# A change to a kernel

A Trainium2 kernel in raw Bass for eight cores. Each change is traced through the code before it is run; then its result is given, and at the end why.

## The inputs

From the reference program:

~~~python
kernel_name = 'mk_seq_postln_d1_jaxref_2048_b321e4'
~~~

The reference program's inputs, by name, type and shape, before any split over the cores:

~~~text
L0_attn_hidden_states: float32 [8, 2048, 2048]
L0_attn_q_a_w: float32 [1536, 2048]
L0_attn_q_a_ln_w: float32 [1536]
L0_attn_q_b_w: float32 [3072, 1536]
L0_attn_kv_a_w: float32 [576, 2048]
L0_attn_kv_a_ln_w: float32 [512]
L0_attn_kv_b_w: float32 [4096, 512]
L0_attn_o_w: float32 [2048, 2048]
L0_ffn_gate_w: float32 [5632, 2048]
L0_ffn_up_w: float32 [5632, 2048]
L0_ffn_down_w: float32 [2048, 5632]
L0_ffn_gate_s: float32 [5632]
L0_ffn_up_s: float32 [5632]
L0_ffn_down_s: float32 [2048]
~~~

## The kernel

This version passes the check below. Parts that the changes do not touch are left out, as marked.

~~~python
import numpy as np
from contextlib import ExitStack
import concourse.bass as bass
import concourse.mybir as mybir
from concourse.bass_utils import run_bass_kernel_spmd
F32 = mybir.dt.float32
BF16 = mybir.dt.bfloat16
AX = mybir.AxisListType.X
AF = mybir.ActivationFunctionType
ALU = mybir.AluOpType
D = 2048
H = 16
NOPE, ROPE, VD = 128, 64, 128
QHD = NOPE + ROPE
QL = 1536
LAT = 512
KVA = LAT + ROPE
INTER = 5632
EPS_RMS = 1e-6
EPS_LN = 1e-5
DC = D // 128
QLC = QL // 128
LATC = LAT // 128
IC = INTER // 128
HALF = IC // 2
NEG = -1.0e30
def after(eng, sem, count):
    if count > 0:
        eng.wait_ge(sem, count)
def open_sems(nc, es, names):
    return [es.enter_context(nc.semaphore(n)) for n in names.split()]
def latent(nc, io, T, S):
    NP = S // 512
    NX = 7
    NR = 3
    with ExitStack() as es:
        def sb(name, shape, dt=BF16):
            return es.enter_context(nc.sbuf_tensor(name, list(shape), dt))
        OX, Qp, c_fm, kpe_lo, cI, cMask = T["OX"], T["Qp"], T["c_fm"], T["kpe_lo"], T["cI"], T["cMask"]
        rqa = sb("rqa_fm", [128, QLC * S])
        qln, kln = T["qln_c"], T["kln_c"]
        qa_w = [OX[:, j * D:(j + 1) * D] for j in range(QLC)]
        kv_w = [OX[:, (QLC + j) * D:(QLC + j + 1) * D] for j in range(LATC)]
        pe_w = Qp[:, 0:DC * ROPE]
        x0 = DC * ROPE
        xq = [Qp[:, x0 + i * 2048:x0 + (i + 1) * 2048] for i in range(NX)]
        qbw = [sb(f"qbw{i}", [128, QL]) for i in range(NR)]
        cosf = sb("cosf", [128, S])
        sinf = sb("sinf", [128, S])
        cRotT = sb("cRotT", [128, 128])
        rot32 = sb("rot32", [128, 128], F32)
        ones = sb("ones32", [128, 128], F32)
        rbc = sb("rbc", [128, S], F32)
        kcos = sb("kcos", [64, 512], F32)
        ksin = sb("ksin", [64, 512], F32)
        kraw = sb("kraw", [128, 512], F32)
        accC = sb("accC", [128, 512], F32)
        accQ = sb("accQ", [128, 512], F32)
        sq = [sb(f"sq{i}", [128, 512], F32) for i in range(2)]
        rc = sb("rc", [128, 512], F32)
        P = [es.enter_context(nc.psum_tensor(f"pL{b}", [128, 512], F32)) for b in range(8)]
        pC, pK, pS, pQ = P[0:4], P[4], P[5], P[6:8]
        t1, t2 = sq, [accC, accQ]
        raw = [kraw[:].bitcast(BF16)[:, i * 512:(i + 1) * 512] for i in range(2)]
        w_in = open_sems(nc, es, " ".join(f"l_w{j}" for j in range(LATC + 1 + QLC)))
        x_in = open_sems(nc, es, " ".join(f"l_x{j}" for j in range(NX)))
        qb_in = open_sems(nc, es, " ".join(f"l_qb{j}" for j in range(NR)))
        (consts, casts, kc_in, init, xquad, c_mm, k_mm, q_mm, sumc_mm, rot_mm, sumq_mm, sqc, accc, sqq, accq, rqa_ok,
         msc, rootc, rc_ok, c_out, kraw_ok, kr1, kr2, kpe_ok, msq, rootq, rbc_ok, prod, q_out, raw_ok, qrot, r1, r2,
         r3) = open_sems(
            nc, es, "l_consts l_casts l_kc_in l_init l_xquad l_c_mm l_k_mm l_q_mm l_sumc_mm l_rot_mm l_sumq_mm l_sqc"
# ... lines 72 to 77 left out
        with nc.Block(no_gpsimd_drain=True) as blk:
            @blk.gpsimd
            def _(gp):
                def load_x(n):
                    m = n - NX
                    if m >= 0:
                        if m % 4 == 3:
                            gp.wait_ge(q_mm, QLC * (m // 4 + 1))
                        else:
                            gp.wait_ge(xquad, 3 * (m // 4) + m % 4 + 1)
                    gp.dma_start(out=xq[n % NX], in_=io["xq"][n]).then_inc(x_in[n % NX], 16)
                gp.dma_start(out=kv_w[0], in_=io["kva_t"][0]).then_inc(w_in[0], 16)
                for n in range(4):
                    load_x(n)
                for j in range(1, LATC):
                    gp.dma_start(out=kv_w[j], in_=io["kva_t"][j]).then_inc(w_in[j], 16)
                gp.dma_start(out=pe_w, in_=io["kpe_t"]).then_inc(w_in[LATC], 16)
                for j in range(QLC):
                    gp.dma_start(out=qa_w[j], in_=io["qa_t"][j]).then_inc(w_in[LATC + 1 + j], 16)
                for n in range(4, 7):
                    load_x(n)
                gp.dma_start(out=cI[:], in_=io["ident"]).then_inc(casts, 16)
                gp.dma_start(out=cMask[:], in_=io["mask"]).then_inc(casts, 16)
                gp.dma_start(out=cRotT[:], in_=io["rotT"]).then_inc(casts, 16)
                gp.dma_start(out=cosf[:], in_=io["cos_fm2"]).then_inc(casts, 16)
                gp.dma_start(out=sinf[:], in_=io["sin_fm2"]).then_inc(casts, 16)
                for n in range(7, 4 * NP):
                    load_x(n)
                for n, ch in enumerate(chunks):
                    after(gp, prod, NP * (n - NR + 1))
                    gp.dma_start(out=qbw[n % NR][:], in_=io["qb_t"][ch]).then_inc(qb_in[n % NR], 16)
            @blk.sync
            def _(sp):
                sp.dma_start(out=qln[:], in_=io["qaln_cols"]).then_inc(consts, 16)
                sp.dma_start(out=kln[:], in_=io["kvln_cols"]).then_inc(consts, 16)
                sp.dma_start(out=rot32[:], in_=io["rotT"]).then_inc(consts, 16)
                for t in range(NP):
                    after(sp, kpe_ok, t)
                    sp.dma_start(out=kcos[:], in_=io["cos_fm2"][0:64, t * 512:(t + 1) * 512]).then_inc(kc_in, 16)
                    sp.dma_start(out=ksin[:], in_=io["sin_fm2"][0:64, t * 512:(t + 1) * 512]).then_inc(kc_in, 16)
            @blk.tensor
            def _(pe):
                def group(t, ps, w, width, done, last=False):
                    for d in range(DC):
# ... lines 122 to 124 left out
                        mm = pe.matmul(ps, w[:, d * width:(d + 1) * width], xq[n % NX][:, (d % 4) * 512:(d % 4 + 1) * 512],
# ... lines 126 to 184 left out
            def _(act):
                act.wait_ge(consts, 48)
                for t in range(NP):
# ... lines 188 to 202 left out
                    for j in range(QLC):
# ... lines 204 to 218 left out
                        act.activation(rqa[:, j * S + t * 512:j * S + (t + 1) * 512], pQ[m % 2][:], AF.Copy,
                                       scale=qln[:, j:j + 1]).then_inc(rqa_ok, 1)
# ... lines 221 to 230 left out
            def _(dve):
# ... lines 232 to 278 left out
                def finish_rope(m):
                    _, ch, piece = items[m]
# ... lines 281 to 290 left out
                for m, (n, ch, piece) in enumerate(items):
                    tok = slice(piece * 512, (piece + 1) * 512)
                    if m == 0:
                        norm_q(NP - 1)
                        dve.wait_ge(rbc_ok, NP)
                    dve.wait_ge(prod, m + 1)
                    if ch < 16:
                        dve.tensor_mul(OX[:, ch * S + piece * 512:ch * S + (piece + 1) * 512], pC[m % 4][:],
                                       rbc[:, tok]).then_inc(q_out, 1)
                    else:
                        dve.wait_ge(raw_ok, pe_count(m) + 1)
                        dve.tensor_mul(t1[pe_count(m) % 2][:], pC[m % 4][:], cosf[:, tok]).then_inc(q_out, 1)
# ... lines 303 to 307 left out
def attention(nc, io, T, S):
    TC, NP = S // 128, S // 512
    NE, ND = 4, 4
    ROWS = H * TC
    with ExitStack() as es:
        def sb(name, shape, dt=BF16):
            return es.enter_context(nc.sbuf_tensor(name, list(shape), dt))
        def ps(name, shape):
            return es.enter_context(nc.psum_tensor(name, list(shape), F32))
        kfm = [sb(f"kfm{i}", [128, S]) for i in range(2)]
        vt = [sb(f"vt{i}", [128, TC * 256]) for i in range(2)]
        kw = [sb(f"kw{i}", [128, LAT]) for i in range(2)]
        vw = [sb(f"vw{i}", [128, LATC * 256]) for i in range(2)]
        E = [sb(f"E{i}", [128, S]) for i in range(NE)]
        PT = [sb(f"PT{i}", [128, TC * 512]) for i in range(2)]
        Dg = [sb(f"Dg{i}", [128, 128]) for i in range(ND)]
        stat = sb("astat", [128, 4 * 8], F32)
        pD = [ps(f"pD{i}", [128, 1024]) for i in range(3)]
        pM = [ps(f"pM{i}", [128, 512]) for i in range(2)]
        cI, cMask, c_fm, OX, Qp = T["cI"], T["cMask"], T["c_fm"], T["OX"], T["Qp"]
        kpe = [T["kpe_lo"], sb("kpe_hi", [128, S])]
        kw_in = open_sems(nc, es, "a_kw0 a_kw1")
        vw_in = open_sems(nc, es, "a_vw0 a_vw1")
        (score, mx, negmax, expd, summed, rsum, diag, turned, t_act, t_dve, kprod, k_out, vprod, v_out, pv, o_out,
         khi_in, khi_zero) = open_sems(
            nc, es, "a_score a_mx a_negmax a_expd a_summed a_rsum a_diag a_turned a_t_act a_t_dve a_kprod a_k_out"
# ... lines 334 to 339 left out
        def seg0(r):
            return (r // TC) * segs[TC] + segs[r % TC]
# ... lines 342 to 373 left out
        with nc.Block(no_gpsimd_drain=True) as blk:
            @blk.gpsimd
            def _(gp):
                def diagonal(r):
                    gp.wait_ge(rsum, r + 1)
                    if r >= ND:
                        gp.wait_ge(turned, gr0(r - ND + 1))
                    c0 = 8 * (r % 4)
                    gp.tensor_scalar_mul(Dg[r % ND][:], cI[:], stat[:, c0 + 5:c0 + 6]).then_inc(diag, 1)
                def load_weights(h):
                    after(gp, kprod, NP * (h - 1))
                    gp.dma_start(out=kw[h % 2][:], in_=io["kvbk_l"][h]).then_inc(kw_in[h % 2], 16)
                    if h % 2 == 0:
                        after(gp, vprod, 8 * (h // 2 - 1))
                        gp.dma_start(out=vw[(h // 2) % 2][:], in_=io["kvbv_p"][h // 2]).then_inc(vw_in[(h // 2) % 2], 16)
# ... lines 389 to 399 stand in the diff
                def take_bank(b):
                    if freed[b] is not None:
                        pe.wait_ge(*freed[b])
                    return b
                def keys(h, j):
                    b = take_bank(bank_of["k", h, j])
                    pe.wait_ge(kw_in[h % 2], 16 * (h // 2 + 1))
                    for l in range(LATC):
                        mm = pe.matmul(pM[b][:], kw[h % 2][:, l * 128:(l + 1) * 128],
                                       c_fm[:, l * S + j * 512:l * S + (j + 1) * 512],
                                       start=(l == 0), stop=(l == LATC - 1))
                    mm.then_inc(kprod, 1)
                    freed[b] = (k_out, h * NP + j + 1)
                def values(p, j):
                    b = take_bank(bank_of["v", p, j])
                    pe.wait_ge(vw_in[p % 2], 16 * (p // 2 + 1))
                    for t in (2 * j, 2 * j + 1):
                        for l in range(LATC):
                            mm = pe.matmul(pM[b][:, (t % 2) * 256:(t % 2 + 1) * 256],
# ... lines 419 to 423 left out
                def scores(r, g):
# ... lines 425 to 432 left out
                    for c in range(g * 1024, g * 1024 + width(qc, g), 512):
# ... lines 434 to 441 left out
                        mm = pe.matmul(bank, Qp[:, pch * S + qc * 128:pch * S + (qc + 1) * 128],
                                       kpe[h // 8][:, c:c + n], start=False, stop=True)
                    mm.then_inc(score, 1)
                def transposes(s, g):
                    r = s - 3
                    if not 0 <= r < ROWS or g >= ngr[r % TC]:
                        return
                    qc = r % TC
                    b = take_bank(bank_of[r, g])
                    pe.wait_ge(diag, r + 1)
                    for kt in range(4 * g, min(4 * g + 4, qc + 1)):
                        mm = pe.matmul(pM[b][:, (kt % 4) * 128:(kt % 4 + 1) * 128], E[r % NE][:, kt * 128:(kt + 1) * 128],
                                       Dg[r % ND][:], start=True, stop=True)
                    mm.then_inc(turned, 1)
                    freed[b] = (t_dve, dve0(r) + g // 2 + 1) if g % 2 else (t_act, act0(r) + g // 2 + 1)
                def apply(s, half):
# ... lines 458 to 467 left out
                    for kt in range(half * 2 * (qb + 1), (half + 1) * 2 * (qb + 1)):
                        q0 = max(0, kt - 4 * qb) * 128
                        v0 = kt * 256 + (h % 2) * 128
                        mm = pe.matmul(pM[0][:, q0:512], vt[(h // 2) % 2][:, v0:v0 + 128],
# ... lines 472 to 491 left out
            def _(act):
                def copy_turned(s, g):
                    r = s - 3
                    if not 0 <= r < ROWS or g >= ngr[r % TC]:
                        return
                    qc, n = r % TC, r // 4
                    k = min(4, qc + 1 - 4 * g)
                    act.wait_ge(turned, gr0(r) + g + 1)
                    after(act, pv, n - 1)
                    dst = PT[n % 2][:].rearrange("p (k q) -> p k q", q=512)
                    act.copy(dst[:, 4 * g:4 * g + k, (qc % 4) * 128:(qc % 4 + 1) * 128],
                             pM[bank_of[r, g]][:, 0:k * 128].rearrange("p (k q) -> p k q", q=128)).then_inc(t_act, 1)
                def exponentials(r, g):
                    if not 0 <= r < ROWS or g >= nseg[r % TC]:
                        return
                    qc, c0 = r % TC, 8 * (r % 4)
# ... lines 508 to 512 left out
                    act.activation(E[r % NE][:, g * 1024:g * 1024 + n], pD[i % 3][:, 0:n], AF.Exp,
                                   bias=stat[:, c0 + 2:c0 + 3],
                                   accum_out=stat[:, c0 + 3 + g:c0 + 4 + g]).then_inc(expd, 1)
# ... lines 516 to 529 left out
            def _(dve):
# ... lines 531 to 533 left out
                def copy_turned(s, g):
                    r = s - 3
                    if not 0 <= r < ROWS or g >= ngr[r % TC]:
                        return
                    qc, n = r % TC, r // 4
                    k = min(4, qc + 1 - 4 * g)
                    dve.wait_ge(turned, gr0(r) + g + 1)
                    after(dve, pv, n - 1)
                    dst = PT[n % 2][:].rearrange("p (k q) -> p k q", q=512)
                    dve.tensor_copy(dst[:, 4 * g:4 * g + k, (qc % 4) * 128:(qc % 4 + 1) * 128],
                                    pM[bank_of[r, g]][:, 0:k * 128].rearrange("p (k q) -> p k q", q=128)).then_inc(t_dve, 1)
                def row_max(r, g):
                    if r >= ROWS or g >= nseg[r % TC]:
                        return
                    qc, c0 = r % TC, 8 * (r % 4)
# ... lines 549 to 557 left out
                def inverse_sum(r):
                    if not 0 <= r < ROWS:
                        return
                    qc, c0 = r % TC, 8 * (r % 4)
                    dve.wait_ge(expd, seg0(r) + nseg[qc])
                    tot = stat[:, c0 + 3:c0 + 4]
                    if nseg[qc] == 2:
                        dve.tensor_add(tot, tot, stat[:, c0 + 4:c0 + 5]).then_inc(summed, 1)
                        dve.wait_ge(summed, longs(r) + 1)
                    after(dve, diag, r - 3)
                    dve.reciprocal(stat[:, c0 + 5:c0 + 6], tot).then_inc(rsum, 1)
                dve.memset(kpe[1][0:64, :], 0.0).then_inc(khi_zero, 1)
                for j in range(NP):
                    key_piece(0, j)
                for s in range(SLOTS):
                    row_max(s, 0)
                    inverse_sum(s - 2)
                    copy_turned(s, 1)
                    row_max(s, 1)
# ... lines 577 to 710 stand in the diff
    HT = GT // 2
    DP = D // 512
    QT = IC // 4
    R = 6
    PG = 2 * IC + DP * QT
    QE = QT - 5
    with ExitStack() as es:
        def sb(name, shape, dt=BF16):
            return es.enter_context(nc.sbuf_tensor(name, list(shape), dt))
        h_fm = sb("h_fm", [128, IC * GT])
        ring = [sb(f"fw{i}", [128, D]) for i in range(R)]
        x1p = sb("x1p", [128, TB * 512])
        dsb = sb("dsb", [128, D], F32)
        sil = [sb(f"sil{i}", [128, HT], F32) for i in range(2)]
        gates = sb("gates_sb", [128, IC], F32)
        ups = sb("ups_sb", [128, IC], F32)
        bst = sb("bst", [128, TB * DP * 6], F32)
# ... lines 728 to 733 stand in the diff
        x1_rows, x2_rows = T["x1_rows"], T["x2_rows"]
        slots = open_sems(nc, es, " ".join(f"f_w{i}" for i in range(R)))
        rows_in = open_sems(nc, es, "f_row0 f_row1 f_row2 f_row3")
        spill = open_sems(nc, es, "f_spill0 f_spill1")
        (scales, gate_mm, up_mm, down_q, down_mm, silu, hdn, evict, added, stat, x1_in, mean_var, var_ok, root, rstd_ok,
# ... lines 739 to 744 stand in the diff
                return OXf[:, s * 1024:s * 1024 + 512]
            return OXf[:, tc * D + dp * 512:tc * D + (dp + 1) * 512]
        def row0(i):
            return OXf[:, i * 4096:(i + 1) * 4096].rearrange("p (a b) -> p a b", a=4)[:, :, 0:512]
# ... lines 749 to 754 stand in the diff
                        grp, i = m // PG, m % PG
                        if i < 2 * IC:
                            gp.wait_ge(gate_mm if i % 2 == 0 else up_mm, 2 * (grp * IC + i // 2) + 2)
                        else:
                            dp, q = (i - 2 * IC) // QT, (i - 2 * IC) % QT
                            if q == QT - 1:
                                gp.wait_ge(down_mm, TB * (grp * DP + dp + 1))
                            else:
                                gp.wait_ge(down_q, (grp * DP + dp) * (QT - 1) + q + 1)
                    i = n % PG
                    if i < 2 * IC:
                        src = io["gate_l"][i // 2] if i % 2 == 0 else io["up_l"][i // 2]
                    else:
                        src = io["down_q"][i - 2 * IC]
                    gp.dma_start(out=ring[n % R][:], in_=src).then_inc(slots[n % R], 16)
            @blk.sync
# ... lines 771 to 777 stand in the diff
                        sp.dma_start(
                            out=x1p[:].rearrange("p (t c) -> p t c", t=TB),
                            in_=x1_rows[grp * GT:(grp + 1) * GT, dp * 512:(dp + 1) * 512].rearrange(
                                "(t p) c -> p t c", p=128)).then_inc(x1_in, 16)
                        if grp == 0:
                            for tc in range(TB):
                                sp.wait_ge(stat, TB * dp + tc + 1)
                                sp.dma_start(out=x2_rows[tc * 128:(tc + 1) * 128, dp * 512:(dp + 1) * 512],
                                             in_=piece(0, dp, tc)).then_inc(spill[dp % 2], 16)
                    if grp == 0:
                        sp.wait_ge(spill[0], 16 * TB * DP // 2)
                        sp.wait_ge(spill[1], 16 * TB * DP // 2)
# ... lines 790 to 794 left out
                        for tc in range(TB):
                            sp.wait_ge(row_ok, tc + 1)
                            sp.dma_start(out=out_hbm[tc * 128:(tc + 1) * 128, :].rearrange("p (a b) -> p a b", a=4),
                                         in_=row0(tc % 4)).then_inc(stored, 16)
                            if tc + 4 < TB:
                                sp.wait_ge(stored, 16 * (tc + 1))
                                load_row(tc + 4)
                for tc in range(TB):
                    sp.wait_ge(row_ok, TB + tc + 1)
                    sp.dma_start(out=out_hbm[GT + tc * 128:GT + (tc + 1) * 128, 0:D // 2],
                                 in_=OXf[:, tc * D:tc * D + D // 2]).then_inc(stored, 16)
                sp.wait_ge(stored, 16 * 2 * TB)
            @blk.tensor
# ... lines 808 to 813 stand in the diff
                        for j, (freed, done) in enumerate(((silu, gate_mm), (hdn, up_mm))):
                            n = grp * PG + 2 * ii + j
                            take_tile(n)
                            for half in range(2):
                                b = b0 + 2 * j + half
                                if ii >= 2:
                                    pe.wait_ge(freed, 2 * (k - 2) + half + 1)
                                elif grp > 0:
                                    pe.wait_ge(evict, TB * (grp * DP - 1) + b + 1)
                                c0 = grp * GT + half * HT
                                for d in range(DC):
                                    mm = pe.matmul(P[b][:], ring[n % R][:, d * 128:(d + 1) * 128],
# ... lines 826 to 831 stand in the diff
                            n = grp * PG + 2 * IC + dp * QT + q
                            take_tile(n)
                            for hf in range(2):
                                for i4 in range(4):
                                    ii = 4 * q + i4
                                    for tc in range(4 * hf, 4 * hf + 4):
                                        if ii == 0 and dp > 0:
                                            pe.wait_ge(evict, TB * (grp * DP + dp - 1) + tc + 1)
                                        elif ii == 0 and tc % 4 == 0:
                                            pe.wait_ge(hdn, 2 * (grp * IC + IC - 1 + hf))
                                        mm = pe.matmul(P[tc][:], h_fm[:, ii * GT + tc * 128:ii * GT + (tc + 1) * 128],
                                                       ring[n % R][:, i4 * 512:(i4 + 1) * 512],
                                                       start=(ii == 0), stop=(ii == IC - 1))
                                        if ii == IC - 1:
                                            mm.then_inc(down_mm, 1)
                            if q < QT - 1:
                                mm.then_inc(down_q, 1)
                for tc in range(TB):
                    for q in range(QE, QT):
                        n = NG * PG - QT + q
                        if tc == 0:
                            take_tile(n)
                        for i4 in range(4):
                            ii = 4 * q + i4
                            mm = pe.matmul(P[tc][:], h_fm[:, ii * GT + tc * 128:ii * GT + (tc + 1) * 128],
                                           ring[n % R][:, i4 * 512:(i4 + 1) * 512], start=False, stop=(ii == IC - 1))
# ... lines 858 to 868 stand in the diff
                                           scale=gates[:, ii:ii + 1]).then_inc(silu, 1)
                    if grp == 0:
                        act.wait_ge(var_ok, 1)
                        act.activation(rstd[:], rstd[:], AF.Sqrt).then_inc(root, 1)
                for tc in range(TB):
                    col = rstd[:, tc:tc + 1]
                    act.wait_ge(var_ok, tc + 2)
                    act.activation(col, col, AF.Sqrt).then_inc(root, 1)
                    row = OXf[:, tc * D + D // 2:(tc + 1) * D]
                    act.wait_ge(nmr_ok, tc + 2)
                    act.activation(row, row, AF.Identity, bias=nmr[:, tc:tc + 1], scale=col).then_inc(row_act, 1)
                    act.wait_ge(row_act, tc + 1)
                    act.dma_start(out=out_hbm[GT + tc * 128:GT + (tc + 1) * 128, D // 2:D],
                                  in_=row).then_inc(stored_act, 16)
# ... lines 883 to 891 stand in the diff
                            dve.wait_ge(silu, m + 1)
                            dve.scalar_tensor_tensor(
                                h_fm[:, ii * GT + half * HT:ii * GT + (half + 1) * HT], P[4 * (ii % 2) + 2 + half][:],
                                ups[:, ii:ii + 1], sil[half][:], op0=ALU.mult, op1=ALU.mult).then_inc(hdn, 1)
                        if grp > 0 and ii % 4 == 3 and ii // 4 < TB:
                            tc = ii // 4
                            dve.wait_ge(rows_in[tc % 4], 16 * (tc // 4 + 1))
                            dve.tensor_scalar(row0(tc % 4), row0(tc % 4), mv[:, 2 * tc:2 * tc + 1],
                                              rstd[:, tc:tc + 1], op0=ALU.subtract, op1=ALU.mult).then_inc(row_ok, 1)
                    if grp > 0:
                        dve.wait_ge(stored, 16 * TB)
                    for dp in range(DP - grp):
# ... lines 904 to 906 left out
                        for tc in range(TB):
                            dve.wait_ge(down_mm, e + tc + 1)
                            dve.tensor_tensor(piece(grp, dp, tc), P[tc][:], dsb[:, dp * 512:(dp + 1) * 512],
                                              ALU.mult).then_inc(evict, 1)
# ... lines 911 to 919 left out
                    if grp == 0:
# ... lines 921 to 925 left out
                        var = mv[:].rearrange("p (t c) -> p t c", c=2)[:, :, 1]
# ... lines 927 to 930 left out
                        mean = mv[:].rearrange("p (t c) -> p t c", c=2)[:, :, 0]
# ... lines 932 to 956 left out
def build_program(S=2048):
# ... lines 958 to 968 left out
    io = {k: nc.dram_tensor(k, s, F32, kind="ExternalInput").ap() for k, s in shapes.items()}
    out_hbm = nc.dram_tensor("out", [S, D], F32, kind="ExternalOutput").ap()
    with ExitStack() as es:
        def sb(stack, name, shape, dt=BF16, **kw):
            return stack.enter_context(nc.sbuf_tensor(name, list(shape), dt, **kw))
        T = {"x1_rows": nc.dram_tensor("x1_rows", [S, D], BF16).ap(),
             "x2_rows": nc.dram_tensor("x2_rows", [S // 2, D], F32).ap()}
        T["cI"] = sb(es, "cI", [128, 128])
        T["cMask"] = sb(es, "cMask", [128, 128])
        T["stats"] = sb(es, "stats", [128, 22], F32)
# ... lines 979 to 994 stand in the diff
    qb = inputs["L0_attn_q_b_w"]
    kvb = inputs["L0_attn_kv_b_w"]
    gate_w = inputs["L0_ffn_gate_w"]
    up_w = inputs["L0_ffn_up_w"]
    down_w = inputs["L0_ffn_down_w"]
    o_w = inputs["L0_attn_o_w"]
    d = {}
    d["qa_t"] = ac(inputs["L0_attn_q_a_w"].reshape(QLC, 128, DC, 128).transpose(0, 3, 2, 1).reshape(QLC, 128, D))
# ... lines 1003 to 1050 left out
def kernel(**inputs):
    x = np.asarray(inputs["L0_attn_hidden_states"])
    B, S, _ = x.shape
# ... lines 1054 to 1065 left out
~~~

## The check

Each version is built for the chip and then run in the instruction-level simulator with its race detector on. The run must end, and the outputs must be finite and agree with the reference within bounds. A version can fail by a data race, a semaphore race, a deadlock, NaN or inf, wrong values, a read of memory that it has not written, or a refusal by the build. The simulator fills memory that was never written with NaN and refuses most reads of bytes that still belong to an earlier tile.

## Change 1, to the kernel above

~~~diff
--- before.py
+++ after.py
@@ -389,11 +389,27 @@
                 gp.dma_start(out=kpe[1][64:128, :], in_=kpe[0][0:64, :]).then_inc(khi_in, 16)
                 for h in range(3):
                     load_weights(h)
+                def load_out(hv):
+                    gp.dma_start(out=T["ow_tile"][hv], in_=io["ow_l"][hv]).then_inc(T["ow_in"], 16)
                 for r in range(ROWS):
                     diagonal(r)
+                    if r == 9 * TC + 4:
+                        gp.wait_ge(khi_in, 16)
+                        gp.wait_ge(score, seg0(9 * TC))
+                        for hv in (13, 14, 4):
+                            load_out(hv)
+                    if r > 9 * TC and r % TC == 8:
+                        h = r // TC - 1
+                        gp.wait_ge(score, seg0((h + 1) * TC))
+                        load_out(5 + h - 8)
+                    if r == TC * (H - 1) + 4:
+                        gp.wait_ge(kprod, H * NP)
+                        gp.wait_ge(vprod, H * 4)
+                        for hv in range(4):
+                            load_out(hv)
                     if r % TC == TC - 1 and r // TC + 3 < H:
                         load_weights(r // TC + 3)
-                gp.wait_ge(khi_in, 16)
+                gp.wait_ge(T["ow_in"], 16 * len(T["ow_early"]))
             @blk.tensor
             def _(pe):
                 freed = [None, None]
@@ -577,134 +593,8 @@
                     copy_turned(s, 3)
                     for h, j in keys_at(s):
                         key_piece(h, j)
-def out_projection(nc, io, T, S):
+def output_and_ffn(nc, io, T, S, out_hbm):
     TC = S // 128
-    with ExitStack() as es:
-        def sb(name, shape, dt=BF16):
-            return es.enter_context(nc.sbuf_tensor(name, list(shape), dt))
-        ow = sb("ow_bf", [128, DC * D])
-        x2 = sb("x2", [128, D], F32)
-        x1tm = [sb(f"x1tm{i}", [128, D]) for i in range(2)]
-        xst = [sb(f"xst4_{i}", [128, D], F32) for i in range(2)]
-        junk = sb("junk4", [128, D])
-        own = [sb(f"stg_a4{i}", [128, 1024], F32) for i in range(2)]
-        pOP = es.enter_context(nc.psum_tensor("pOP", [128, D], F32))
-        pTR = es.enter_context(nc.psum_tensor("pTR4", [128, 512], F32))
-        stage, stats, cI, OX = T["stage"], T["stats"], T["cI"], T["OX"]
-        (st0, st1, cast, own0, own1, own_cast, x_in0, x_in1, prod, resid, sums, negmean, mean, square, var, recip,
-         root, applied, xpose, xevict, x1_st0, x1_st1) = open_sems(
-            nc, es, "a4_st0 a4_st1 a4_cast a4_own0 a4_own1 a4_own_cast a4_x_in0 a4_x_in1 a4_prod a4_resid a4_sums"
-            " a4_negmean a4_mean a4_square a4_var a4_recip a4_root a4_applied a4_xpose a4_xevict a4_x1_st0 a4_x1_st1")
-        x1_st = [x1_st0, x1_st1]
-        landed, own_landed, x_in = [st0, st1], [own0, own1], [x_in0, x_in1]
-        with nc.Block(no_gpsimd_drain=True) as blk:
-            @blk.sync
-            def _(sp):
-                n = 0
-                for d in range(0, DC, 2):
-                    for c in range(0, D, 512):
-                        after(sp, cast, n - 1)
-                        sp.dma_start(out=stage[n % 2][:], in_=io["ow_l"][d][:, c:c + 512]).then_inc(landed[n % 2], 16)
-                        n += 1
-            @blk.gpsimd
-            def _(gp):
-                def store(t):
-                    gp.wait_ge(applied, t + 1)
-                    gp.dma_start(out=T["x1_rows"][t * 128:(t + 1) * 128, :],
-                                 in_=x1tm[t % 2][:]).then_inc(x1_st[t % 2], 16)
-                for t in range(TC):
-                    after(gp, resid, t - 1)
-                    gp.dma_start(out=xst[t % 2][:], in_=io["x"][t * 128:(t + 1) * 128, :]).then_inc(x_in[t % 2], 16)
-                    if t > 0:
-                        store(t - 1)
-                store(TC - 1)
-                for par in range(2):
-                    gp.wait_ge(x1_st[par], 16 * (TC // 2))
-            @blk.tensor
-            def _(pe):
-                def transposes(t):
-                    pe.wait_ge(applied, t + 1)
-                    for d4 in range(4):
-                        after(pe, xevict, 4 * t + d4)
-                        for dd in range(4):
-                            c = (d4 * 4 + dd) * 128
-                            mm = pe.matmul(pTR[:, dd * 128:(dd + 1) * 128], x1tm[t % 2][:, c:c + 128], cI[:],
-                                           start=True, stop=True)
-                        mm.then_inc(xpose, 1)
-                for t in range(TC):
-                    after(pe, resid, t)
-                    for hv in range(DC):
-                        if t == 0:
-                            if hv % 2 == 0:
-                                pe.wait_ge(cast, 4 * (hv // 2 + 1))
-                            else:
-                                pe.wait_ge(own_cast, 2 * (hv // 2 + 1))
-                        for j in range(4):
-                            mm = pe.matmul(pOP[:, j * 512:(j + 1) * 512],
-                                           OX[:, hv * S + t * 128:hv * S + (t + 1) * 128],
-                                           ow[:, hv * D + j * 512:hv * D + (j + 1) * 512],
-                                           start=(hv == 0), stop=(hv == DC - 1))
-                    mm.then_inc(prod, 1)
-                    if t > 0:
-                        transposes(t - 1)
-                transposes(TC - 1)
-            @blk.scalar
-            def _(act):
-                m = 0
-                for d in range(1, DC, 2):
-                    for c in range(0, D, 1024):
-                        after(act, own_cast, m - 1)
-                        act.dma_start(out=own[m % 2][:], in_=io["ow_l"][d][:, c:c + 1024]).then_inc(own_landed[m % 2], 16)
-                        act.wait_ge(own_landed[m % 2], 16 * (m // 2 + 1))
-                        act.copy(ow[:, d * D + c:d * D + c + 1024], own[m % 2][:]).then_inc(own_cast, 1)
-                        m += 1
-                for t in range(TC):
-                    act.wait_ge(negmean, t + 1)
-                    act.wait_ge(resid, t + 1)
-                    after(act, root, t)
-                    act.activation(junk[:], x2[:], AF.Square, bias=stats[:, 11:12],
-                                   accum_out=stats[:, 12:13]).then_inc(square, 1)
-                    act.wait_ge(recip, t + 1)
-                    act.activation(stats[:, 13:14], stats[:, 13:14], AF.Sqrt).then_inc(root, 1)
-            @blk.vector
-            def _(dve):
-                def evict(t):
-                    for d4 in range(4):
-                        dve.wait_ge(xpose, 4 * t + d4 + 1)
-                        dve.tensor_copy(bass.AP(OX, d4 * 4 * S + t * 128, [[DC * S, 128], [S, 4], [1, 128]]),
-                                        pTR[:].rearrange("p (a b) -> p a b", a=4)).then_inc(xevict, 1)
-                n = 0
-                for d in range(0, DC, 2):
-                    for c in range(0, D, 512):
-                        dve.wait_ge(landed[n % 2], 16 * (n // 2 + 1))
-                        dve.tensor_copy(ow[:, d * D + c:d * D + c + 512], stage[n % 2][:]).then_inc(cast, 1)
-                        n += 1
-                for t in range(TC):
-                    if t > 0:
-                        evict(t - 1)
-                    dve.wait_ge(prod, t + 1)
-                    dve.wait_ge(x_in[t % 2], 16 * (t // 2 + 1))
-                    after(dve, applied, t)
-                    dve.tensor_add(x2[:], pOP[:], xst[t % 2][:]).then_inc(resid, 1)
-                    dve.wait_ge(resid, t + 1)
-                    dve.reduce_sum(stats[:, 10:11], x2[:], axis=AX).then_inc(sums, 1)
-                    dve.wait_ge(sums, t + 1)
-                    dve.tensor_scalar_mul(stats[:, 11:12], stats[:, 10:11], -1.0 / D).then_inc(negmean, 1)
-                    dve.tensor_scalar_mul(stats[:, 14:15], stats[:, 10:11], 1.0 / D).then_inc(mean, 1)
-                    dve.wait_ge(square, t + 1)
-                    dve.tensor_scalar(stats[:, 13:14], stats[:, 12:13], 1.0 / D, EPS_LN,
-                                      op0=ALU.mult, op1=ALU.add).then_inc(var, 1)
-                    dve.wait_ge(var, t + 1)
-                    dve.reciprocal(stats[:, 13:14], stats[:, 13:14]).then_inc(recip, 1)
-                    dve.wait_ge(root, t + 1)
-                    dve.wait_ge(mean, t + 1)
-                    if t > 1:
-                        dve.wait_ge(xpose, 4 * (t - 1))
-                        dve.wait_ge(x1_st[t % 2], 16 * (t // 2))
-                    dve.tensor_scalar(x1tm[t % 2][:], x2[:], stats[:, 14:15], stats[:, 13:14],
-                                      op0=ALU.subtract, op1=ALU.mult).then_inc(applied, 1)
-                evict(TC - 1)
-def ffn(nc, io, T, S, out_hbm):
     NG = 2
     GT = S // NG
     TB = GT // 128
@@ -728,6 +618,14 @@
         mv = sb("mv", [128, TB * 2], F32)
         rstd = sb("rstd", [128, TB], F32)
         nmr = sb("nmr", [128, TB], F32)
+        ow = [h_fm[:, i * D:(i + 1) * D] for i in range(DC)]
+        c0 = DC * D
+        y = [h_fm[:, c0 + i * 2 * D:c0 + (i + 1) * 2 * D].bitcast(F32) for i in range(2)]
+        y_bf = [h_fm[:, c0 + 4 * D + i * D:c0 + 4 * D + (i + 1) * D] for i in range(2)]
+        xst = [x1p[:].bitcast(F32), dsb[:]]
+        st1 = sb("st1", [128, 2 * 24], F32)
+        mv1 = sb("mv1", [128, 4], F32)
+        rs1 = sb("rs1", [128, 4], F32)
         P = [es.enter_context(nc.psum_tensor(f"pF{b}", [128, 512], F32)) for b in range(8)]
         OX = T["OX"]
         OXf = OX[:].bitcast(F32)
@@ -739,6 +637,16 @@
          nmr_ok, row_ok, row_act, stored, stored_act) = open_sems(
             nc, es, "f_scales f_gate_mm f_up_mm f_down_q f_down_mm f_silu f_hdn f_evict f_added f_stat f_x1_in"
             " f_mean_var f_var_ok f_root f_rstd_ok f_nmr_ok f_row_ok f_row_act f_stored f_stored_act")
+        (ow_late, x_in0, x_in1, y_mm, y_sum, y_stat, y_mv, y_var, y_root, y_rs, y_nm, y_ok, y_turn, y_act, y_dve, st0,
+         st1_) = open_sems(
+            nc, es, "o_late o_x_in0 o_x_in1 o_y_mm o_y_sum o_y_stat o_y_mv o_y_var o_y_root o_y_rs o_y_nm o_y_ok o_y_turn"
+            " o_y_act o_y_dve o_x1_st0 o_x1_st1")
+        x_in, x1_st = [x_in0, x_in1], [st0, st1_]
+        cI = T["cI"]
+        order = [hv for hv in T["ow_early"]] + [hv for hv in range(DC) if hv not in T["ow_early"]]
+        late = [hv for hv in range(DC) if hv not in T["ow_early"]]
+        def turned_to(t, g):
+            return OX[:].rearrange("p (d t) -> p d t", t=S)[:, 4 * g:4 * g + 4, t * 128:(t + 1) * 128]
         def piece(grp, dp, tc):
             if grp == 0:
                 s = (dp * TB + tc) % DC
@@ -749,6 +657,8 @@
         with nc.Block(no_gpsimd_drain=True) as blk:
             @blk.gpsimd
             def _(gp):
+                for hv in late:
+                    gp.dma_start(out=ow[hv], in_=io["ow_l"][hv]).then_inc(ow_late, 16)
                 for n in range(NG * PG):
                     m = n - R
                     if m >= 0:
@@ -771,7 +681,18 @@
             def _(sp):
                 sp.dma_start(out=gates[:], in_=io["gates_c"]).then_inc(scales, 16)
                 sp.dma_start(out=ups[:], in_=io["ups_c"]).then_inc(scales, 16)
+                for t in range(TC + 1):
+                    if t < TC:
+                        after(sp, y_sum, 4 * (t - 1))
+                        sp.dma_start(out=xst[t % 2], in_=io["x"][t * 128:(t + 1) * 128, :]).then_inc(x_in[t % 2], 16)
+                    if t > 0:
+                        sp.wait_ge(y_ok, t)
+                        sp.dma_start(out=x1_rows[(t - 1) * 128:t * 128, :],
+                                     in_=y_bf[(t - 1) % 2]).then_inc(x1_st[(t - 1) % 2], 16)
+                sp.wait_ge(y_sum, 4 * TC)
                 sp.dma_start(out=dsb[:], in_=io["downs_b"]).then_inc(scales, 16)
+                for par in range(2):
+                    sp.wait_ge(x1_st[par], 16 * (TC // 2))
                 for grp in range(NG):
                     for dp in range(DP):
                         after(sp, added, TB * (grp * DP + dp))
@@ -808,6 +729,31 @@
             def _(pe):
                 def take_tile(n):
                     pe.wait_ge(slots[n % R], 16 * (n // R + 1))
+                def transposes(t, g):
+                    pe.wait_ge(y_ok, t + 1)
+                    m = 4 * t + g
+                    if m >= 2:
+                        pe.wait_ge(y_dve if g % 2 else y_act, m // 2)
+                    for i in range(4):
+                        mm = pe.matmul(P[6 + g % 2][:, i * 128:(i + 1) * 128],
+                                       y_bf[t % 2][:, (4 * g + i) * 128:(4 * g + i + 1) * 128], cI[:],
+                                       start=True, stop=True)
+                    mm.then_inc(y_turn, 1)
+                pe.wait_ge(T["ow_in"], 16 * len(T["ow_early"]))
+                for t in range(TC):
+                    for j in range(4):
+                        u = 4 * t + j
+                        after(pe, y_sum, u - 5)
+                        for i, hv in enumerate(order):
+                            if u == 0 and hv == late[0]:
+                                pe.wait_ge(ow_late, 16 * len(late))
+                            mm = pe.matmul(P[u % 6][:], OX[:, hv * S + t * 128:hv * S + (t + 1) * 128],
+                                           ow[hv][:, j * 512:(j + 1) * 512], start=(i == 0), stop=(i == DC - 1))
+                        mm.then_inc(y_mm, 1)
+                        if t > 0 and j in (1, 2):
+                            transposes(t - 1, 2 * j - 2)
+                            transposes(t - 1, 2 * j - 1)
+                pe.wait_ge(y_sum, 4 * TC)
                 for grp in range(NG):
                     for ii in range(IC):
                         k, b0 = grp * IC + ii, 4 * (ii % 2)
@@ -826,6 +772,12 @@
                                                    OX[:, d * S + c0:d * S + c0 + HT],
                                                    start=(d == 0), stop=(d == DC - 1))
                                 mm.then_inc(done, 1)
+                            if k == 0:
+                                transposes(TC - 1, 2 * j)
+                                transposes(TC - 1, 2 * j + 1)
+                        if k == 0:
+                            pe.wait_ge(y_act, 2 * TC)
+                            pe.wait_ge(y_dve, 2 * TC)
                     for dp in range(DP):
                         last = grp == NG - 1 and dp == DP - 1
                         for q in range(QE if last else QT):
@@ -858,11 +810,30 @@
                     mm.then_inc(down_mm, 1)
             @blk.scalar
             def _(act):
+                def copy_turned(t, g):
+                    act.wait_ge(y_turn, 4 * t + g + 1)
+                    act.copy(turned_to(t, g), P[6][:].rearrange("p (a b) -> p a b", a=4)).then_inc(y_act, 1)
+                for t in range(TC):
+                    c = 2 * (t % 2)
+                    if t > 0:
+                        copy_turned(t - 1, 0)
+                        copy_turned(t - 1, 2)
+                    act.wait_ge(y_var, t + 1)
+                    act.activation(rs1[:, c:c + 1], rs1[:, c:c + 1], AF.Sqrt).then_inc(y_root, 1)
+                    act.wait_ge(y_nm, t + 1)
+                    if t >= 2:
+                        act.wait_ge(y_turn, 4 * (t - 1))
+                        act.wait_ge(x1_st[t % 2], 16 * (t // 2))
+                    act.activation(y_bf[t % 2], y[t % 2], AF.Identity, bias=rs1[:, c + 1:c + 2],
+                                   scale=rs1[:, c:c + 1]).then_inc(y_ok, 1)
                 act.wait_ge(scales, 48)
                 for grp in range(NG):
                     for ii in range(IC):
                         for half in range(2):
                             m = 2 * (grp * IC + ii) + half
+                            if m == 2:
+                                copy_turned(TC - 1, 0)
+                                copy_turned(TC - 1, 2)
                             act.wait_ge(gate_mm, m + 1)
                             after(act, hdn, m - 1)
                             act.activation(sil[half][:], P[4 * (ii % 2) + half][:], AF.Silu,
@@ -883,9 +854,37 @@
                 act.wait_ge(stored_act, 16 * TB)
             @blk.vector
             def _(dve):
+                def copy_turned(t, g):
+                    dve.wait_ge(y_turn, 4 * t + g + 1)
+                    dve.tensor_copy(turned_to(t, g), P[7][:].rearrange("p (a b) -> p a b", a=4)).then_inc(y_dve, 1)
+                for t in range(TC):
+                    b, c = t % 2, 2 * (t % 2)
+                    dve.wait_ge(x_in[b], 16 * (t // 2 + 1))
+                    after(dve, y_ok, t - 1)
+                    for j in range(4):
+                        u, cols = 4 * t + j, slice(j * 512, (j + 1) * 512)
+                        dve.wait_ge(y_mm, u + 1)
+                        dve.tensor_add(y[b][:, cols], P[u % 6][:], xst[b][:, cols]).then_inc(y_sum, 1)
+                        dve.wait_ge(y_sum, u + 1)
+                        dve.bn_stats(st1[:, b * 24 + j * 6:b * 24 + (j + 1) * 6], y[b][:, cols]).then_inc(y_stat, 1)
+                        if t > 0 and j in (1, 2):
+                            copy_turned(t - 1, 2 * j - 1)
+                    dve.wait_ge(y_stat, 4 * (t + 1))
+                    dve.bn_aggr(mv1[:, c:c + 2], st1[:, b * 24:(b + 1) * 24]).then_inc(y_mv, 1)
+                    dve.wait_ge(y_mv, t + 1)
+                    dve.tensor_scalar(rs1[:, c:c + 1], mv1[:, c + 1:c + 2], 1.0, EPS_LN,
+                                      op0=ALU.mult, op1=ALU.add).then_inc(y_var, 1)
+                    dve.wait_ge(y_root, t + 1)
+                    dve.reciprocal(rs1[:, c:c + 1], rs1[:, c:c + 1]).then_inc(y_rs, 1)
+                    dve.wait_ge(y_rs, t + 1)
+                    dve.scalar_tensor_tensor(rs1[:, c + 1:c + 2], mv1[:, c:c + 1], -1.0, rs1[:, c:c + 1],
+                                             op0=ALU.mult, op1=ALU.mult).then_inc(y_nm, 1)
+                copy_turned(TC - 1, 1)
                 dve.wait_ge(scales, 48)
                 for grp in range(NG):
                     for ii in range(IC):
+                        if grp == 0 and ii == 1:
+                            copy_turned(TC - 1, 3)
                         for half in range(2):
                             m = 2 * (grp * IC + ii) + half
                             dve.wait_ge(up_mm, m + 1)
@@ -979,16 +978,19 @@
         T["qln_c"] = sb(es, "qln_c", [128, QLC], F32)
         T["kln_c"] = sb(es, "kln_c", [128, LATC], F32)
         T["OX"] = sb(es, "OX", [128, DC * S], side="right")
+        T["ow_in"] = open_sems(nc, es, "ow_in")[0]
         with ExitStack() as phA:
             T["c_fm"] = sb(phA, "c_fm", [128, LATC * S])
             T["kpe_lo"] = sb(phA, "kpe_lo", [128, S])
             T["Qp"] = sb(phA, "Qp", [128, 8 * S])
             latent(nc, io, T, S)
+            extra = sb(phA, "ow_extra", [128, 2 * D])
+            T["ow_tile"] = ([T["c_fm"][:, i * D:(i + 1) * D] for i in range(4)] + [T["kpe_lo"][:]]
+                            + [T["Qp"][:, i * D:(i + 1) * D] for i in range(8)]
+                            + [extra[:, i * D:(i + 1) * D] for i in range(2)])
+            T["ow_early"] = [13, 14, 4, 5, 6, 7, 8, 9, 10, 11, 0, 1, 2, 3]
             attention(nc, io, T, S)
-        with ExitStack() as phO:
-            T["stage"] = [sb(phO, f"stage{i}", [128, 512], F32) for i in range(2)]
-            out_projection(nc, io, T, S)
-        ffn(nc, io, T, S, out_hbm)
+        output_and_ffn(nc, io, T, S, out_hbm)
     return nc
 def _host_prep(inputs, S=2048):
     ac = np.ascontiguousarray
~~~

### Trace

1. Hunks in order.
 - Attention, GPSIMD: `load_out` casts 14 tiles of `ow_l` into `T["ow_tile"]` on `ow_in`. The final wait moves from `khi_in` to `ow_in`.
 - `out_projection` is removed and its work moves into `output_and_ffn`.
 - New views over `h_fm`: `ow[0..15]`, `y[2]`, `y_bf[2]`. `xst` is laid over `x1p` and `dsb`. New `st1`, `mv1`, `rs1` and 17 semaphores.
 - GPSIMD loads the late tiles; SP loads x, stores x1 and loads `dsb`; TensorE, ScalarE and VectorE take the y loop plus a tail, TensorE's inside k=0.
 - `build_program`: `ow_in`, `extra`, `ow_tile`, `ow_early`.

2. Are the loaded bytes the ones `ow` names? The order is `c_fm` (tiles 0–3), `kpe_lo` (4), `Qp` (5–12), `extra` (13, 14), each tile 4096 bytes. `latent` frees its tensors before `extra` is taken, so `extra` follows `Qp`. After `phA` closes, `h_fm` is the first tensor taken on that side, so it starts where `c_fm` did and `ow[i]` is tile i. Late tiles are 12 and 15, and `gp.dma_start(out=ow[hv]...)` writes them.

3. Space in attention, bytes per partition: OX 65536. Small tensors 256+256+88+48+16 = 664, about 704 if padded to 32. `c_fm`, `kpe_lo`, `Qp`, `extra` 16384+4096+32768+8192 = 61440. `kfm` 8192, `vt` 16384, `kw` 2048, `vw` 4096, `E` 16384, `PT` 32768, `Dg` 1024, `stat` 128, `kpe_hi` 4096 = 85120. Total 212800. The Trainium skill gives about 208 KiB usable, which is 212992. It fits, narrowly. The FFN phase is near 202880.

4. Are the tiles free when loaded? At r=148 the waits are `khi_in` 16 and `score` seg0(144): heads 0–8 are scored, and `kpe[h // 8]` uses `kpe_lo` only for heads 0–7. At r=152 h=8 and tile 5 (`Qp` chunk 0) follows seg0(144); at r=248 h=14 loads tile 11. The definition of `pch` is left out; eight chunks with `kpe[h // 8]` fit h%8. At r=244 `kprod` 64 and `vprod` 64 cover every matmul read of `c_fm`. Loads are 3+7+4 = 14, so the wait is 224, met only by all of them.

5. Can the r=244 wait hang? `keys_at` is left out. `load_weights(15)`, at r=207, already waits for `kprod` 56, which is heads 0–13 by the end of head 12. The same pace gives head 15 by r=239. Values of pair 7 are needed for head 14's own output. No cycle appears in the printed lines.

6. TensorE y loop: u=0..5 take banks 0–5 without a wait. At u=6 `after(pe, y_sum, u - 5)` waits 1, the add that frees bank 0. At u=63 it waits 58. Transposes use banks 6 and 7: m=2 waits `y_act` 1 and m=3 waits `y_dve` 1, the previous copies of those banks. Each bank has one reader.

7. Does the y loop cycle? At t=1 TensorE issues u=4, u=5, then waits `y_ok` 1. Tile 0's statistics need only u=0..3 and x. VectorE then does j=1 and copies (0,1), and ScalarE copies (0,0). Groups 2 and 3 wait for those copies, which precede them in each engine's own program. SP loads x for t before storing t-1, so `x_in` is not held up by `y_ok` of the same tile.

8. Normalization: `y_var`, `y_root`, `y_rs`, `y_nm` chain `rs1` across engines. The arithmetic is (y-mean)/sqrt(var+eps), as in the removed code. Reuse of `y[b]` waits `y_ok` t-1; reuse of `y_bf` inside the loop waits `y_turn` 4(t-1) and `x1_st` 16*(t//2). At t=2 this is 4 and 16, which closes that reuse. `turned_to` writes token tile t only, after the y matmuls of t.

9. Tail at k=0: gate matmuls use banks 0 and 1 and tokens 0–1023. The last loop transposes waited 29 copies on each side, so tiles 0–13 are turned. transposes(15,0) and (15,1) follow. Up uses banks 2 and 3. transposes(15,2) waits `y_act` 31, given by ScalarE at m=2 after silu 0 and 1, whose gate matmuls are done. transposes(15,3) waits `y_dve` 31, given before VectorE's `scales` wait. At ii=1 VectorE makes it 32, and TensorE waits 32 on both before banks 4–7. No hang.

10. What is overwritten when `h_fm` takes its real values? Column block ii starts at ii*1024. Blocks 0–31 cover `ow`: all reads precede `up_mm` on TensorE. Blocks 32–39 cover `y`: ScalarE's reads precede its silu increments, which VectorE waits for. Blocks 40–43 cover `y_bf`, from 40960 to 45056.

11. Who else reads `y_bf`? TensorE (closed by order before `up_mm`) and the SP stores `in_=y_bf[(t - 1) % 2]`. Inside the loop the highest store wait is t=15's `x1_st[1]` 112 and t=14's `x1_st[0]` 112, covering tiles 0–13. The stores of tiles 14 and 15 are awaited only by SP: `sp.wait_ge(x1_st[par], 16 * (TC // 2))`.

12. Does VectorE inherit that wait before ii=40? Its waits from the tail on are `y_turn`, `scales` 48, `up_mm`, `silu` and `rows_in` for grp 1. `dsb`, the last part of `scales`, is issued before SP's `x1_st` wait. In the FFN loop TensorE waits `slots`, `silu`, `hdn` and, at k=0, `y_ok`, `y_act` and `y_dve`; GPSIMD waits `gate_mm` and `up_mm`; ScalarE waits `scales`, `y_turn`, `gate_mm` and `hdn`. `x1_in` follows SP's wait but is used with the down products, after all 44 blocks. No semaphore path orders the two stores before the `hdn` writes at ii=40..43.

13. Could the queue close it? `dsb` follows the stores on SP's queue. The Trainium skill says that, within one queue of one SDMA engine, a later completion means an earlier descriptor has finished reading, though not writing. With 128 partitions on both DMAs this plausibly protects the bytes in practice. It also names the completion semaphore as the ordering a kernel has. The code elsewhere waits `stored` even before a same-queue `load_row` over stored bytes. Whether the race detector credits the queue is not shown.

14. Weighing: values, banks, semaphore totals and liveness trace clean, and space is narrow. The one open pair is the SP store reads of `y_bf` for tiles 14 and 15 against VectorE's writes of `h_fm` blocks 40–43, with no semaphore between them. A detector that goes by semaphores should report it; a detector that orders one queue's reads would let it pass. The forecast leans narrowly to a data race.

Verdict before the run: it fails with a data race (chance of passing: 45 in 100).

### Result

The version read memory that it had not written, or went out of bounds.

~~~text
RuntimeError: Attempt to read data for sbuf tensor h_fm (id: 54) accessed memory that's potentially conflicting with
  - ow_extra (line 972, 
~~~

## Trying a fix

The message, cut after `ow_extra (line 972,`, refuses a read through `h_fm` of bytes that belong to `ow_extra`. `order` starts with 13, so TensorE's first y matmul reads `ow[13]`, a view of `h_fm`, while `load_out(13)` wrote that tile through `extra`. Step 2 showed equal addresses, but the read uses another tensor. The line `ow = [h_fm[:, i * D:(i + 1) * D] ...]` set it off; the other 13 early tiles, written through `c_fm`, `kpe_lo`, `Qp` and `extra`, repeat the slip. The repair must read each tile through its writer. Keeping `phA` open and building the 44 h blocks from its 15 tiles (30 blocks) plus 14 new blocks avoids both freed handles and a copy. Steps 11 and 12 also found `y_bf` stores whose `x1_st` waits VectorE does not inherit; those waits therefore go before `dsb`.

~~~diff
--- before.py
+++ after.py
@@ -608,5 +608,5 @@
         def sb(name, shape, dt=BF16):
             return es.enter_context(nc.sbuf_tensor(name, list(shape), dt))
-        h_fm = sb("h_fm", [128, IC * GT])
+        h_top = sb("h_top", [128, IC * GT - 15 * D])
         ring = [sb(f"fw{i}", [128, D]) for i in range(R)]
         x1p = sb("x1p", [128, TB * 512])
@@ -619,8 +619,9 @@
         rstd = sb("rstd", [128, TB], F32)
         nmr = sb("nmr", [128, TB], F32)
-        ow = [h_fm[:, i * D:(i + 1) * D] for i in range(DC)]
-        c0 = DC * D
-        y = [h_fm[:, c0 + i * 2 * D:c0 + (i + 1) * 2 * D].bitcast(F32) for i in range(2)]
-        y_bf = [h_fm[:, c0 + 4 * D + i * D:c0 + 4 * D + (i + 1) * D] for i in range(2)]
+        ow = T["ow_tile"] + [h_top[:, 0:D]]
+        hblk = [w[:, i * GT:(i + 1) * GT] for w in T["ow_tile"] for i in range(D // GT)]
+        hblk += [h_top[:, i * GT:(i + 1) * GT] for i in range(IC - len(hblk))]
+        y = [h_top[:, D + i * 2 * D:D + (i + 1) * 2 * D].bitcast(F32) for i in range(2)]
+        y_bf = [h_top[:, 5 * D + i * D:5 * D + (i + 1) * D] for i in range(2)]
         xst = [x1p[:].bitcast(F32), dsb[:]]
         st1 = sb("st1", [128, 2 * 24], F32)
@@ -691,7 +692,7 @@
                                      in_=y_bf[(t - 1) % 2]).then_inc(x1_st[(t - 1) % 2], 16)
                 sp.wait_ge(y_sum, 4 * TC)
-                sp.dma_start(out=dsb[:], in_=io["downs_b"]).then_inc(scales, 16)
                 for par in range(2):
                     sp.wait_ge(x1_st[par], 16 * (TC // 2))
+                sp.dma_start(out=dsb[:], in_=io["downs_b"]).then_inc(scales, 16)
                 for grp in range(NG):
                     for dp in range(DP):
@@ -792,5 +793,5 @@
                                         elif ii == 0 and tc % 4 == 0:
                                             pe.wait_ge(hdn, 2 * (grp * IC + IC - 1 + hf))
-                                        mm = pe.matmul(P[tc][:], h_fm[:, ii * GT + tc * 128:ii * GT + (tc + 1) * 128],
+                                        mm = pe.matmul(P[tc][:], hblk[ii][:, tc * 128:(tc + 1) * 128],
                                                        ring[n % R][:, i4 * 512:(i4 + 1) * 512],
                                                        start=(ii == 0), stop=(ii == IC - 1))
@@ -806,5 +807,5 @@
                         for i4 in range(4):
                             ii = 4 * q + i4
-                            mm = pe.matmul(P[tc][:], h_fm[:, ii * GT + tc * 128:ii * GT + (tc + 1) * 128],
+                            mm = pe.matmul(P[tc][:], hblk[ii][:, tc * 128:(tc + 1) * 128],
                                            ring[n % R][:, i4 * 512:(i4 + 1) * 512], start=False, stop=(ii == IC - 1))
                     mm.then_inc(down_mm, 1)
@@ -891,5 +892,5 @@
                             dve.wait_ge(silu, m + 1)
                             dve.scalar_tensor_tensor(
-                                h_fm[:, ii * GT + half * HT:ii * GT + (half + 1) * HT], P[4 * (ii % 2) + 2 + half][:],
+                                hblk[ii][:, half * HT:(half + 1) * HT], P[4 * (ii % 2) + 2 + half][:],
                                 ups[:, ii:ii + 1], sil[half][:], op0=ALU.mult, op1=ALU.mult).then_inc(hdn, 1)
                         if grp > 0 and ii % 4 == 3 and ii // 4 < TB:
@@ -991,5 +992,5 @@
             T["ow_early"] = [13, 14, 4, 5, 6, 7, 8, 9, 10, 11, 0, 1, 2, 3]
             attention(nc, io, T, S)
-        output_and_ffn(nc, io, T, S, out_hbm)
+            output_and_ffn(nc, io, T, S, out_hbm)
     return nc
 def _host_prep(inputs, S=2048):
~~~

Each `ow` tile is now written and read through one live tensor, and so is each h block. Space is unchanged: 61440 bytes stay from `phA` and `h_top` takes 28672, together the former 90112. `h_top` holds tile 15, `y` and `y_bf` exactly. `scales` 48 now follows both `x1_st` totals, which need only `y_ok`, so no cycle arises. The remaining risks are a left-out line that names `h_fm` and a fault that the early stop hid. Chance of passing: 80 in 100.

The patched version passed the check.

The run confirms that reading each tile through its writer's tensor clears the refusal; the patched version was not run on a chip. By the printed sizes the patched views name the same addresses as before, so that part of the patch only quiets the check; it gives up nothing of the early loads. Moving `dsb` adds order and gives up its overlap with the last stores; no run tested that hunk alone.

## Why change 1 failed

The deciding rule comes from the check: most reads are refused while their bytes still belong to an earlier tile. Before the change `out_projection` wrote and read its weights through its own `ow_bf`, and `ffn` wrote its `h_fm` before reading it, so neither read, through one tensor, bytes that had been written through another.

By the printed sizes the addresses coincide and the wait for 224 on `ow_in` covers the loads, so a chip would likely read the right weights (not run).

The trace in hindsight. Step 2 went wrong. It asked whether the bytes match and closed on "`ow[i]` is tile i", taking equal addresses as enough, although it noted that `phA` closes and that `h_fm` is a later tensor. It did not hold this against the check's own text on bytes of an earlier tile.

Steps 11 to 14 forecast a race on `y_bf`. The failing run stopped at the refused read, and the patched version moved the `dsb` load, so neither run shows what the detector says of the old order. Step 13 held the likely protection: `dsb` follows both stores on SP's queue, and `scales` 48 needs its full completion. Within one ring a later packet's write comes after an earlier packet's read, and both transfers span 128 partitions, so they likely use the same rings. Step 14 should not have let that pair decide the forecast.

The waits in step 4 and the block ranges in step 10 hold.

To carry over. When data is loaded in one phase through tensors that close before the next phase reads it through a new tensor at the same address, check that writer and reader are the same allocation; matching offsets and a completed semaphore do not satisfy this checker.
